# Reordering of the per-block PE and Activation schedules: embedding-group transposes and their copies moved earlier, first-layer ReLU split by half, block loops unrolled by hand

A Trainium2 kernel in raw Bass, reviewed for correctness before it was run.

## The reference

~~~python
import numpy as np
import jax
import jax.numpy as jnp
def _softmax(x, axis=-1):
    return jax.nn.softmax(x, axis=axis)
def _gelu(x):
    return jax.nn.gelu(x, approximate=True)
def _silu(x):
    return jax.nn.silu(x)
def _sigmoid(x):
    return jax.nn.sigmoid(x)
def _layernorm(x, axis=-1, eps=1e-05):
    m = jnp.mean(x, axis=axis, keepdims=True)
    v = jnp.var(x, axis=axis, keepdims=True)
    return (x - m) / jnp.sqrt(v + eps)
def _scatter_add(tgt, idx, src, axis=0):
    return tgt.at[idx].add(src)
def _segment_sum(src, seg, n):
    return jax.ops.segment_sum(src, seg, n)
kernel_name = 'mk_dlrm_tower_d1_rec_r8_07d3df'
def setup_inputs(seed: int=0):
    np.random.seed(seed)
    _w = jnp.asarray
    def _rec_inputs():
        import jax
        import jax.numpy as jnp
        _tk = jax.random.key(seed)
        dense_ctx = jax.random.normal(jax.random.fold_in(_tk, 190), (512, 16), jnp.float32)
        ids = jnp.stack([jax.random.randint(jax.random.fold_in(_tk, 200 + f), (512,), 0, v, jnp.int32) for f, v in enumerate([1250, 125000, 1000, 1000, 12500, 1250, 1250, 1250, 12500, 1250, 1250, 12500, 1000, 1250, 12500, 12500, 1000, 1000, 12500, 1000, 12500, 12500, 1250, 1250, 1000, 1000, 1250])], axis=1)
        tbl_0 = 0.05 * jax.random.normal(jax.random.fold_in(_tk, 500 + 0), (1250, 128), jnp.float32)
        tbl_1 = 0.05 * jax.random.normal(jax.random.fold_in(_tk, 500 + 1), (125000, 128), jnp.float32)
        tbl_2 = 0.05 * jax.random.normal(jax.random.fold_in(_tk, 500 + 2), (1000, 128), jnp.float32)
        tbl_3 = 0.05 * jax.random.normal(jax.random.fold_in(_tk, 500 + 3), (1000, 128), jnp.float32)
        tbl_4 = 0.05 * jax.random.normal(jax.random.fold_in(_tk, 500 + 4), (12500, 128), jnp.float32)
        tbl_5 = 0.05 * jax.random.normal(jax.random.fold_in(_tk, 500 + 5), (1250, 128), jnp.float32)
        tbl_6 = 0.05 * jax.random.normal(jax.random.fold_in(_tk, 500 + 6), (1250, 128), jnp.float32)
        tbl_7 = 0.05 * jax.random.normal(jax.random.fold_in(_tk, 500 + 7), (1250, 128), jnp.float32)
        tbl_8 = 0.05 * jax.random.normal(jax.random.fold_in(_tk, 500 + 8), (12500, 128), jnp.float32)
        tbl_9 = 0.05 * jax.random.normal(jax.random.fold_in(_tk, 500 + 9), (1250, 128), jnp.float32)
        tbl_10 = 0.05 * jax.random.normal(jax.random.fold_in(_tk, 500 + 10), (1250, 128), jnp.float32)
        tbl_11 = 0.05 * jax.random.normal(jax.random.fold_in(_tk, 500 + 11), (12500, 128), jnp.float32)
        tbl_12 = 0.05 * jax.random.normal(jax.random.fold_in(_tk, 500 + 12), (1000, 128), jnp.float32)
        tbl_13 = 0.05 * jax.random.normal(jax.random.fold_in(_tk, 500 + 13), (1250, 128), jnp.float32)
        tbl_14 = 0.05 * jax.random.normal(jax.random.fold_in(_tk, 500 + 14), (12500, 128), jnp.float32)
        tbl_15 = 0.05 * jax.random.normal(jax.random.fold_in(_tk, 500 + 15), (12500, 128), jnp.float32)
        tbl_16 = 0.05 * jax.random.normal(jax.random.fold_in(_tk, 500 + 16), (1000, 128), jnp.float32)
        tbl_17 = 0.05 * jax.random.normal(jax.random.fold_in(_tk, 500 + 17), (1000, 128), jnp.float32)
        tbl_18 = 0.05 * jax.random.normal(jax.random.fold_in(_tk, 500 + 18), (12500, 128), jnp.float32)
        tbl_19 = 0.05 * jax.random.normal(jax.random.fold_in(_tk, 500 + 19), (1000, 128), jnp.float32)
        tbl_20 = 0.05 * jax.random.normal(jax.random.fold_in(_tk, 500 + 20), (12500, 128), jnp.float32)
        tbl_21 = 0.05 * jax.random.normal(jax.random.fold_in(_tk, 500 + 21), (12500, 128), jnp.float32)
        tbl_22 = 0.05 * jax.random.normal(jax.random.fold_in(_tk, 500 + 22), (1250, 128), jnp.float32)
        tbl_23 = 0.05 * jax.random.normal(jax.random.fold_in(_tk, 500 + 23), (1250, 128), jnp.float32)
        tbl_24 = 0.05 * jax.random.normal(jax.random.fold_in(_tk, 500 + 24), (1000, 128), jnp.float32)
        tbl_25 = 0.05 * jax.random.normal(jax.random.fold_in(_tk, 500 + 25), (1000, 128), jnp.float32)
        tbl_26 = 0.05 * jax.random.normal(jax.random.fold_in(_tk, 500 + 26), (1250, 128), jnp.float32)
        _rk = jax.random.fold_in(_tk, 7)
        W_top1 = 0.0521996 * jax.random.normal(jax.random.fold_in(_tk, 801), (367, 512), jnp.float32)
        W_top2 = 0.0441942 * jax.random.normal(jax.random.fold_in(_tk, 802), (512, 256), jnp.float32)
        W_top3 = 0.0625 * jax.random.normal(jax.random.fold_in(_tk, 803), (256, 1), jnp.float32)
        b_top1 = jnp.zeros((512,), jnp.float32)
        b_top2 = jnp.zeros((256,), jnp.float32)
        return (dense_ctx, ids, tbl_0, tbl_1, tbl_2, tbl_3, tbl_4, tbl_5, tbl_6, tbl_7, tbl_8, tbl_9, tbl_10, tbl_11, tbl_12, tbl_13, tbl_14, tbl_15, tbl_16, tbl_17, tbl_18, tbl_19, tbl_20, tbl_21, tbl_22, tbl_23, tbl_24, tbl_25, tbl_26, W_top1, b_top1, W_top2, b_top2, W_top3)
    dense_ctx, ids, tbl_0, tbl_1, tbl_2, tbl_3, tbl_4, tbl_5, tbl_6, tbl_7, tbl_8, tbl_9, tbl_10, tbl_11, tbl_12, tbl_13, tbl_14, tbl_15, tbl_16, tbl_17, tbl_18, tbl_19, tbl_20, tbl_21, tbl_22, tbl_23, tbl_24, tbl_25, tbl_26, W_top1, b_top1, W_top2, b_top2, W_top3 = _rec_inputs()
    def _L0_rec_setup():
        import jax, jax.numpy as jnp
        import numpy as np
        def _tri_indices(num_feas):
            return np.array([i * num_feas + j for j in range(1, num_feas) for i in range(j)], dtype=np.int32)
        key = jax.random.key(seed)
        batch, num_feas, embed_dim = (2048, 27, 128)
        inputs = jax.random.normal(key, (batch, num_feas, embed_dim), dtype=jnp.float32)
        return {'inputs': inputs, 'num_feas': num_feas}
    _L0_rec_all = _L0_rec_setup()
    _L0_rec_in = {k: v for k, v in _L0_rec_all.items() if k in ()}
    del _L0_rec_all
    return {'dense_ctx': dense_ctx, 'ids': ids, 'tbl_0': tbl_0, 'tbl_1': tbl_1, 'tbl_2': tbl_2, 'tbl_3': tbl_3, 'tbl_4': tbl_4, 'tbl_5': tbl_5, 'tbl_6': tbl_6, 'tbl_7': tbl_7, 'tbl_8': tbl_8, 'tbl_9': tbl_9, 'tbl_10': tbl_10, 'tbl_11': tbl_11, 'tbl_12': tbl_12, 'tbl_13': tbl_13, 'tbl_14': tbl_14, 'tbl_15': tbl_15, 'tbl_16': tbl_16, 'tbl_17': tbl_17, 'tbl_18': tbl_18, 'tbl_19': tbl_19, 'tbl_20': tbl_20, 'tbl_21': tbl_21, 'tbl_22': tbl_22, 'tbl_23': tbl_23, 'tbl_24': tbl_24, 'tbl_25': tbl_25, 'tbl_26': tbl_26, 'W_top1': W_top1, 'b_top1': b_top1, 'W_top2': W_top2, 'b_top2': b_top2, 'W_top3': W_top3}
def reference(dense_ctx, ids, tbl_0, tbl_1, tbl_2, tbl_3, tbl_4, tbl_5, tbl_6, tbl_7, tbl_8, tbl_9, tbl_10, tbl_11, tbl_12, tbl_13, tbl_14, tbl_15, tbl_16, tbl_17, tbl_18, tbl_19, tbl_20, tbl_21, tbl_22, tbl_23, tbl_24, tbl_25, tbl_26, W_top1, b_top1, W_top2, b_top2, W_top3):
    import jax
    import jax.numpy as jnp
    def _L0_rec_ref(inputs, num_feas):
        import jax, jax.numpy as jnp
        import numpy as np
        def _tri_indices(num_feas):
            return np.array([i * num_feas + j for j in range(1, num_feas) for i in range(j)], dtype=np.int32)
        dot = jnp.einsum('bnd,bmd->bnm', inputs, inputs)
        idx = jnp.asarray(_tri_indices(num_feas))
        flat = dot.reshape(inputs.shape[0], num_feas * num_feas)
        return flat[:, idx]
    e = jnp.stack([tbl_0[ids[:, 0]], tbl_1[ids[:, 1]], tbl_2[ids[:, 2]], tbl_3[ids[:, 3]], tbl_4[ids[:, 4]], tbl_5[ids[:, 5]], tbl_6[ids[:, 6]], tbl_7[ids[:, 7]], tbl_8[ids[:, 8]], tbl_9[ids[:, 9]], tbl_10[ids[:, 10]], tbl_11[ids[:, 11]], tbl_12[ids[:, 12]], tbl_13[ids[:, 13]], tbl_14[ids[:, 14]], tbl_15[ids[:, 15]], tbl_16[ids[:, 16]], tbl_17[ids[:, 17]], tbl_18[ids[:, 18]], tbl_19[ids[:, 19]], tbl_20[ids[:, 20]], tbl_21[ids[:, 21]], tbl_22[ids[:, 22]], tbl_23[ids[:, 23]], tbl_24[ids[:, 24]], tbl_25[ids[:, 25]], tbl_26[ids[:, 26]]], axis=1)
    z = _L0_rec_ref(e, 27)
    z = z.reshape(z.shape[0], -1)
    h = jnp.concatenate([z, dense_ctx], axis=1)
    h = jnp.maximum(h @ W_top1 + b_top1, 0.0)
    h = jnp.maximum(h @ W_top2 + b_top2, 0.0)
    y = h @ W_top3
    return y
_drawn_inputs = setup_inputs
def setup_inputs(seed=0):
    import zlib
    import numpy as np
    out = dict(_drawn_inputs(seed))
    spreads = {'b_top1': (0.0, 0.1), 'b_top2': (0.0, 0.1)}
    factors = {}
    for name, (base, spread) in spreads.items():
        noise = np.random.default_rng([zlib.crc32(name.encode()), seed]).standard_normal(out[name].shape)
        drawn = base * np.exp(spread * noise) if base else spread * noise
        out[name] = jnp.asarray(drawn.astype(out[name].dtype))
    for name, factor in factors.items():
        out[name] = (out[name] * factor).astype(out[name].dtype)
    return out
~~~

## The kernel before

This version passed the check below.

~~~python
import concourse.bass as bass
import concourse.mybir as mybir
from contextlib import ExitStack
F32 = mybir.dt.float32
F32R = mybir.dt.float32r
I32 = mybir.dt.int32
ALU = mybir.AluOpType
ACT = mybir.ActivationFunctionType
P = 128
BATCH, D, DENSE = 512, 128, 16
H1, H2 = 512, 256
ROWS = [1250, 125000, 1000, 1000, 12500, 1250, 1250, 1250, 12500, 1250, 1250, 12500, 1000, 1250,
        12500, 12500, 1000, 1000, 12500, 1000, 12500, 12500, 1250, 1250, 1000, 1000, 1250]
NF = len(ROWS)
BLOCKS = BATCH // P
TP = 125
SMALL = [f for f in range(NF) if ROWS[f] == 1000] + [f for f in range(NF) if ROWS[f] == 1250][:2]
BIG = [f for f in range(NF) if f not in SMALL]
ORDER = SMALL + BIG
NS = len(SMALL)
CHUNKS = [ROWS[f] // TP for f in SMALL]
MAXCH = max(CHUNKS)
PIECES = [[(0, CHUNKS[t] // 2), (CHUNKS[t] // 2, CHUNKS[t])] if t == 0 else [(0, CHUNKS[t])]
          for t in range(NS)]
PIECE0 = [sum(len(p) for p in PIECES[:t]) for t in range(NS)]
RUN = 4
KINDS = sorted(set(CHUNKS))
DONE = [sum(CHUNKS[:t + 1]) for t in range(NS)]
BYACT = 2
LOWAT = 1
RAWS, SPLITS, HOTS, EBANKS = 4, 3, 14, 3
GROUP = 4
GROUPS = [list(range(q, min(q + GROUP, NF))) for q in range(NS, NF, GROUP)]
EARLY = 2
ALL_GROUPS = range(len(GROUPS))
EMB_USES = (list(range(NS - 1)) + [(0, g) for g in ALL_GROUPS] + [NS - 1]
            + [(c, g) for c in range(1, BLOCKS) for g in ALL_GROUPS])
DVE_COPIES = [(c, ALL_GROUPS[-1]) for c in range(1, BLOCKS)]
USE = {what: n for n, what in enumerate(EMB_USES)}
BLOCK_USES = [NS + (c + 1) * len(GROUPS) for c in range(BLOCKS)]
ND = NF - 1
FOLDS = ND // 2
NPAIR = FOLDS * NF
ZW = NPAIR + DENSE
KCH = [(k, min(P, ZW - k)) for k in range(0, ZW, P)]
LANES = 32
QUADS = P // LANES
GCOLS = LANES // 2 * ND
def pair_rows():
    rows = []
    for k in range(FOLDS):
        for p in range(NF):
            a, b = (p, k + 1) if p <= k else (NF - 1 - p, NF - 1 - k)
            i, j = sorted((ORDER[a], ORDER[b]))
            rows.append(j * (j - 1) // 2 + i)
    return rows + list(range(NPAIR, ZW))
def build(nc, ids, small_ids, tables, dense, w1, b1, w2, b2, w3, out):
    ctx = ExitStack()
    with ctx:
        def sb(name, shape, dt=F32):
            return ctx.enter_context(nc.sbuf_tensor(name, shape, dt))
        def ps(name, shape):
            return ctx.enter_context(nc.psum_tensor(name, shape, F32))
        def sem(name):
            return ctx.enter_context(nc.semaphore(name))
        idx = sb("idx", [P, BLOCKS, NF], I32)
        sids = sb("sids", [TP, RAWS, BATCH], I32)
        raw = sb("raw", [TP, RAWS, MAXCH * D])
        hi = sb("hi", [TP, SPLITS, MAXCH * D], F32R)
        lo = sb("lo", [TP, SPLITS, MAXCH * D], F32R)
        hot = sb("hot", [TP, HOTS, BATCH], F32R)
        square = sb("square", [TP, 2, BATCH])
        negrow = sb("negrow", [TP, len(KINDS), MAXCH])
        rowid = sb("rowid", [TP, len(KINDS), MAXCH])
        ident = sb("ident", [P, P])
        upper = sb("upper", [P, FOLDS, NF])
        got = sb("got", [P, BLOCKS, NF - NS, D])
        et = sb("et", [P, BATCH, NF])
        dots = sb("dots", [P, ND, LANES])
        z = sb("z", [P, BLOCKS, ZW])
        zt = sb("zt", [P, len(KCH), P])
        h1t = sb("h1t", [P, H1 // P, P])
        h2t = sb("h2t", [P, H2 // P, P])
        y = sb("y", [P, BLOCKS])
        w1s = sb("w1s", [P, len(KCH), H1])
        w2s = sb("w2s", [P, H1 // P, H2])
        w3s = sb("w3s", [P, H2 // P])
        b1s = sb("b1s", [P, H1 // P])
        b2s = sb("b2s", [P, H2 // P])
        emb = [ps(f"emb{i}", [P, BATCH]) for i in range(EBANKS)]
        gram = ps("gram", [P, 2, 512])
        hid = [ps(f"hid{i}", [P, 2, 256]) for i in range(2)]
        tail = ps("tail", [P, 512])
        zbank = [tail] * (BLOCKS - 1) + [emb[0]]
        hid2 = [tail[:, 0:P], hid[0][:, 0, P:2 * P]]
        def group_views(c, g):
            slots = GROUPS[g]
            return (et[:, c * P:(c + 1) * P, slots[0]:slots[-1] + 1].rearrange("p b q -> p q b"),
                    emb[USE[c, g] % EBANKS][:, 0:len(slots) * P].rearrange("p (q b) -> p q b", b=P))
        def uses_copied(engine, uses):
            by_dve = sum(what in DVE_COPIES for what in EMB_USES[:uses])
            engine.wait_ge(emb_copied, uses - by_dve)
            if by_dve:
                engine.wait_ge(emb_copied_dve, by_dve)
        def z_lines(c):
            return z[:, c, 0:NPAIR].rearrange("p (k i) -> p k i", i=NF)
        idx_in = sem("idx_in")
        table_in = [sem(f"table_in{n}") for n in range(sum(len(p) for p in PIECES))]
        sids_in = [sem(f"sids_in{t}") for t in range(NS)]
        dense_in = sem("dense_in")
        w1_in, w2_in, vec_in = sem("w1_in"), sem("w2_in"), sem("vec_in")
        filled, consts, rows_made = sem("filled"), sem("consts"), sem("rows_made")
        gram_cleared = sem("gram_cleared")
        hi_made, lo_made = sem("hi_made"), sem("lo_made")
        hot_made, act_hot_made, hot_used = sem("hot_made"), sem("act_hot_made"), sem("hot_used")
        squared, warmed = sem("squared"), sem("warmed")
        emb_full, emb_copied, emb_copied_dve = sem("emb_full"), sem("emb_copied"), sem("emb_copied_dve")
        gathered = [[sem(f"gathered{c}_{g}") for g in range(len(GROUPS))] for c in range(BLOCKS)]
        gram_full, dots_made = sem("gram_full"), sem("dots_made")
        folded, z_made = sem("folded"), sem("z_made")
        zt_full, zt_copied = sem("zt_full"), sem("zt_copied")
        h1_full, h1_made = sem("h1_full"), sem("h1_made")
        h2_full, h2_made, h2_high_made = sem("h2_full"), sem("h2_made"), sem("h2_high_made")
        y_full, y_copied, y_out = sem("y_full"), sem("y_copied"), sem("y_out")
        block = ctx.enter_context(nc.Block())
        @block.sync
        def _(sp):
            sp.dma_start(idx[:, :, :], ids.rearrange("(p c) f -> p c f", c=BLOCKS)).then_inc(idx_in, 16)
            for t in range(NS):
                if t >= RAWS:
                    sp.wait_ge(hot_used, DONE[t - RAWS])
                sp.dma_start(sids[:, t % RAWS, :], small_ids[t, :].partition_broadcast(TP)).then_inc(sids_in[t], 16)
                for n, (a, b) in enumerate(PIECES[t]):
                    sp.dma_start(raw[:, t % RAWS, a * D:b * D],
                                 tables[SMALL[t]].rearrange("(p c) d -> p (c d)", p=TP)[:, a * D:b * D]
                                 ).then_inc(table_in[PIECE0[t] + n], 16)
                if t == RAWS:
                    sp.dma_start(z[:, :, NPAIR:ZW], dense.rearrange("(p c) d -> p c d", c=BLOCKS)).then_inc(dense_in, 16)
                    for n, (k, rows) in enumerate(KCH):
                        sp.dma_start(w1s[0:rows, n, :], w1[k:k + rows, :]).then_inc(w1_in, 16)
                    sp.dma_start(w2s[:, :, :], w2.rearrange("(k p) m -> p k m", p=P)).then_inc(w2_in, 16)
                    sp.dma_start(w3s[:, :], w3).then_inc(vec_in, 16)
                    sp.dma_start(b1s[:, :], b1).then_inc(vec_in, 16)
                    sp.dma_start(b2s[:, :], b2).then_inc(vec_in, 16)
            sp.wait_ge(y_copied, BLOCKS)
            sp.dma_start(out.rearrange("(p c) o -> p (c o)", c=BLOCKS), y[:, :]).then_inc(y_out, 16)
            sp.wait_ge(y_out, 16)
        @block.gpsimd
        def _(pool):
            for n, ch in enumerate(KINDS):
                nc.gpsimd.iota(rowid[:, n, 0:ch], pattern=[[1, ch]], base=0, channel_multiplier=ch,
                               allow_small_or_imprecise_dtypes=True).then_inc(rows_made, 1)
                nc.gpsimd.iota(negrow[:, n, 0:ch], pattern=[[-1, ch]], base=0, channel_multiplier=-ch,
                               allow_small_or_imprecise_dtypes=True).then_inc(rows_made, 1)
            nc.gpsimd.memset(ident[:, :], 0.0).then_inc(filled, 1)
            nc.gpsimd.memset(upper[:, :, :], 0.0).then_inc(filled, 1)
            pool.wait_ge(filled, 2)
            nc.gpsimd.affine_select(out=ident[:, :], in_=ident[:, :], compare_op=ALU.not_equal, fill=1.0,
                                    base=0, pattern=[[-1, P]], channel_multiplier=1).then_inc(consts, 1)
            nc.gpsimd.affine_select(out=upper[:, :, :], in_=upper[:, :, :], compare_op=ALU.is_ge, fill=1.0,
                                    base=0, pattern=[[1, FOLDS], [-1, NF]], channel_multiplier=0).then_inc(consts, 1)
            pool.wait_ge(idx_in, 16)
            for c in range(BLOCKS):
                for g, slots in enumerate(GROUPS):
                    for q in slots:
                        pool.indirect_dma_start(got[:, c, q - NS, :], None, tables[ORDER[q]][:, :],
                                                bass.IndirectOffsetOnAxis(idx[:, c, ORDER[q]:ORDER[q] + 1], 0)
                                                ).then_inc(gathered[c][g], 16)
        @block.scalar
        def _(act):
            def split_high(t):
                if t >= SPLITS:
                    act.wait_ge(hot_used, DONE[t - SPLITS])
                for n, (a, b) in enumerate(PIECES[t]):
                    act.wait_ge(table_in[PIECE0[t] + n], 16)
                    nc.scalar.activation(hi[:, t % SPLITS, a * D:b * D], raw[:, t % RAWS, a * D:b * D],
                                         ACT.Copy).then_inc(hi_made, 1)
            def copy_small(t):
                act.wait_ge(hot_used, DONE[t])
                nc.scalar.activation(et[:, :, t], emb[USE[t] % EBANKS][:, :], ACT.Copy).then_inc(emb_copied, 1)
            def copy_groups(c, which):
                for g in which:
                    act.wait_ge(emb_full, c * len(GROUPS) + g + 1)
                    nc.scalar.activation(*group_views(c, g), ACT.Copy).then_inc(emb_copied, 1)
            def one_hots(t):
                act.wait_ge(sids_in[t], 16)
                for i in range(BYACT):
                    ch, m = CHUNKS[t] - BYACT + i, BYACT * t + i
                    if m == 0:
                        act.wait_ge(warmed, 1)
                    if m >= 2:
                        act.wait_ge(act_hot_made, m - 1)
                    nc.scalar.activation(square[:, m % 2, :], sids[:, t % RAWS, :], ACT.Square,
                                         bias=negrow[:, KINDS.index(CHUNKS[t]), ch:ch + 1]
                                         ).then_inc(squared, 1)
                for i in range(BYACT):
                    n, m = DONE[t] - BYACT + i, BYACT * t + i
                    act.wait_ge(squared, m + 1)
                    if n >= HOTS:
                        act.wait_ge(hot_used, n - HOTS + 1)
                    nc.scalar.activation(hot[:, n % HOTS, :], square[:, m % 2, :], ACT.Relu,
                                         bias=1.0, scale=-1.0).then_inc(act_hot_made, 1)
            def fold_first(c):
                act.wait_ge(dots_made, 2 * c + 1)
                nc.scalar.activation(z_lines(c), dots[:, 0:FOLDS, 0:NF], ACT.Copy).then_inc(folded, 1)
            def relu_1(c):
                for half in range(2):
                    act.wait_ge(h1_full, 2 * c + half + 1)
                    for i in range(2):
                        m = 2 * half + i
                        last = nc.scalar.activation(h1t[:, m, :], hid[half][:, i, 0:P], ACT.Relu,
                                                    bias=b1s[:, m:m + 1])
                    last.then_inc(h1_made, 1)
            def relu_2(c):
                act.wait_ge(h2_full, c + 1)
                nc.scalar.activation(h2t[:, 0, :], hid2[0], ACT.Relu, bias=b2s[:, 0:1]).then_inc(h2_made, 1)
            act.wait_ge(rows_made, 2 * len(KINDS))
            nc.scalar.activation(square[:, 0, 0:1], negrow[:, 0, 0:1], ACT.Square).then_inc(warmed, 1)
            split_high(0)
            one_hots(0)
            for t in range(NS):
                if t + 1 < NS:
                    split_high(t + 1)
                    one_hots(t + 1)
                if t == NS - 1:
                    copy_groups(0, ALL_GROUPS)
                copy_small(t)
            copy_groups(1, ALL_GROUPS[:-1])
            fold_first(0)
            act.wait_ge(vec_in, 48)
            for c in range(1, BLOCKS - 1):
                relu_1(c - 1)
                fold_first(c)
                relu_2(c - 1)
                copy_groups(c + 1, ALL_GROUPS[:-1])
            relu_1(BLOCKS - 2)
            fold_first(BLOCKS - 1)
            relu_2(BLOCKS - 2)
            relu_1(BLOCKS - 1)
            relu_2(BLOCKS - 1)
        @block.vector
        def _(dve):
            nc.vector.memset(gram[:, :, :], 0.0).then_inc(gram_cleared, 1)
            dve.wait_ge(rows_made, 2 * len(KINDS))
            for t in range(NS):
                dve.wait_ge(sids_in[t], 16)
                for ch in range(CHUNKS[t] - BYACT):
                    for n, (a, b) in enumerate(PIECES[t]):
                        if ch == a + LOWAT:
                            dve.wait_ge(hi_made, PIECE0[t] + n + 1)
                            nc.vector.tensor_tensor(
                                lo[:, t % SPLITS, a * D:b * D], raw[:, t % RAWS, a * D:b * D],
                                hi[:, t % SPLITS, a * D:b * D].bitcast(F32), ALU.subtract).then_inc(lo_made, 1)
                    n = DONE[t] - CHUNKS[t] + ch
                    if n >= HOTS:
                        dve.wait_ge(hot_used, n - HOTS + 1)
                    nc.vector.tensor_scalar(hot[:, n % HOTS, :], sids[:, t % RAWS, :],
                                            rowid[:, KINDS.index(CHUNKS[t]), ch:ch + 1], None,
                                            ALU.is_equal).then_inc(hot_made, 1)
            def relu_2_high(c):
                dve.wait_ge(h2_full, c + 1)
                nc.vector.tensor_scalar(h2t[:, 1, :], hid2[1], b2s[:, 1:2], 0.0, ALU.add, ALU.max
                                        ).then_inc(h2_high_made, 1)
            def copy_last_group(c):
                dve.wait_ge(emb_full, (c + 1) * len(GROUPS))
                nc.vector.tensor_copy(*group_views(c, ALL_GROUPS[-1])).then_inc(emb_copied_dve, 1)
            def copy_y(c):
                dve.wait_ge(y_full, c + 1)
                nc.vector.tensor_copy(y[:, c:c + 1], tail[:, H2:H2 + 1]).then_inc(y_copied, 1)
            dve.wait_ge(consts, 2)
            dve.wait_ge(vec_in, 48)
            copy_last_group(1)
            for c in range(BLOCKS):
                dve.wait_ge(gram_full, c + 1)
                if c:
                    dve.wait_ge(z_made, c)
                    dve.wait_ge(folded, c)
                for a, b in ((0, FOLDS), (FOLDS, ND)):
                    nc.vector.transpose(
                        dots[:, a:b, :].rearrange("p j (h g) -> p j h g", h=2),
                        gram[:, :, 0:GCOLS].rearrange("p h (g j) -> p j h g", j=ND)[:, a:b]
                    ).then_inc(dots_made, 1)
                dve.wait_ge(dots_made, 2 * c + 2)
                dve.wait_ge(folded, c + 1)
                nc.vector.copy_predicated(z_lines(c), upper[:, :, :].bitcast(I32),
                                          dots[:, ND - 1:FOLDS - 1:-1, NF - 1::-1]).then_inc(z_made, 1)
                if c:
                    relu_2_high(c - 1)
                if 0 < c < BLOCKS - 1:
                    copy_y(c - 1)
                if c == 1:
                    copy_last_group(c + 1)
                dve.wait_ge(zt_full, c + 1)
                full = len(KCH) - 1
                nc.vector.tensor_copy(zt[:, 0:full, :].rearrange("p n b -> p (n b)"),
                                      zbank[c][:, 0:full * P]).then_inc(zt_copied, 1)
                nc.vector.tensor_copy(zt[0:KCH[-1][1], full, :],
                                      zbank[c][0:KCH[-1][1], full * P:(full + 1) * P]).then_inc(zt_copied, 1)
                if c == BLOCKS - 2:
                    copy_last_group(c + 1)
                if c == BLOCKS - 1:
                    copy_y(c - 1)
            relu_2_high(BLOCKS - 1)
            copy_y(BLOCKS - 1)
        @block.tensor
        def _(pe):
            def look_up(t):
                bank = emb[USE[t] % EBANKS]
                if USE[t] >= EBANKS:
                    uses_copied(pe, USE[t] - EBANKS + 1)
                for n, (a, b) in enumerate(PIECES[t]):
                    for r in range(a, b, RUN):
                        chunks = range(r, min(r + RUN, b))
                        if r == a:
                            pe.wait_ge(hi_made, PIECE0[t] + n + 1)
                        for ch in chunks:
                            act_ch = ch - (CHUNKS[t] - BYACT)
                            if act_ch < 0:
                                pe.wait_ge(hot_made, DONE[t] - CHUNKS[t] - BYACT * t + ch + 1)
                            else:
                                pe.wait_ge(act_hot_made, BYACT * t + act_ch + 1)
                            nc.tensor.matmul(bank[:, :], hi[:, t % SPLITS, ch * D:(ch + 1) * D],
                                             hot[:, (DONE[t] - CHUNKS[t] + ch) % HOTS, :],
                                             start=(ch == 0), stop=False)
                        if r == a:
                            pe.wait_ge(lo_made, PIECE0[t] + n + 1)
                        for ch in chunks:
                            nc.tensor.matmul(bank[:, :], lo[:, t % SPLITS, ch * D:(ch + 1) * D],
                                             hot[:, (DONE[t] - CHUNKS[t] + ch) % HOTS, :],
                                             start=False, stop=(ch == CHUNKS[t] - 1)).then_inc(hot_used, 1)
            def transpose_groups(c, which):
                for g in which:
                    n = USE[c, g]
                    pe.wait_ge(gathered[c][g], 16 * len(GROUPS[g]))
                    if n >= EBANKS:
                        uses_copied(pe, n - EBANKS + 1)
                    for i, q in enumerate(GROUPS[g]):
                        last = nc.tensor.transpose(emb[n % EBANKS][:, i * P:(i + 1) * P],
                                                   got[:, c, q - NS, :], ident[:, :])
                    last.then_inc(emb_full, 1)
            def some_dots(c, quarter):
                if quarter == 0:
                    uses_copied(pe, BLOCK_USES[c])
                    if c:
                        pe.wait_ge(dots_made, 2 * c)
                for g in range(quarter * LANES // 4, (quarter + 1) * LANES // 4):
                    for s in range(QUADS):
                        b = c * P + s * LANES + g
                        last = nc.tensor.matmul(
                            gram[s * LANES:s * LANES + ND, g // 16, g % 16 * ND:(g % 16 + 1) * ND],
                            et[:, b, 0:ND], et[:, b, 1:NF], start=True, stop=True)
                if quarter == 3:
                    last.then_inc(gram_full, 1)
            def transpose_z(c):
                if c == 0:
                    pe.wait_ge(dense_in, 16)
                pe.wait_ge(z_made, c + 1)
                if zbank[c] is not tail:
                    uses_copied(pe, BLOCK_USES[c])
                elif c:
                    pe.wait_ge(y_copied, c)
                for n, (k, rows) in enumerate(KCH):
                    last = nc.tensor.transpose(zbank[c][0:rows, n * P:(n + 1) * P], z[:, c, k:k + rows],
                                               ident[:, :])
                last.then_inc(zt_full, 1)
            def layer_1(c, half):
                if c:
                    pe.wait_ge(h1_made, 2 * (c - 1) + half + 1)
                    if half == 0:
                        pe.wait_ge(h2_high_made, c)
                for i in range(2):
                    m = 2 * half + i
                    for n, (k, rows) in enumerate(KCH):
                        if m == 0 and n != 1:
                            pe.wait_ge(zt_copied, 2 * c + (n > 0) + 1)
                        last = nc.tensor.matmul(hid[half][:, i, 0:P], w1s[0:rows, n, m * P:(m + 1) * P],
                                                zt[0:rows, n, :], start=(n == 0), stop=(n == len(KCH) - 1))
                last.then_inc(h1_full, 1)
            def layer_2(c):
                if c:
                    pe.wait_ge(y_copied, c)
                for half in range(2):
                    pe.wait_ge(h1_made, 2 * c + half + 1)
                    for m in range(H2 // P):
                        for k in range(2 * half, 2 * half + 2):
                            last = nc.tensor.matmul(hid2[m], w2s[:, k, m * P:(m + 1) * P], h1t[:, k, :],
                                                    start=(k == 0), stop=(k == H1 // P - 1))
                last.then_inc(h2_full, 1)
            def layer_3(c):
                pe.wait_ge(h2_made, c + 1)
                pe.wait_ge(h2_high_made, c + 1)
                for k in range(H2 // P):
                    last = nc.tensor.matmul(tail[:, H2:H2 + 1], h2t[:, k, :], w3s[:, k:k + 1],
                                            start=(k == 0), stop=(k == H2 // P - 1))
                last.then_inc(y_full, 1)
            for t in range(NS - 1):
                look_up(t)
            pe.wait_ge(consts, 2)
            transpose_groups(0, ALL_GROUPS)
            look_up(NS - 1)
            pe.wait_ge(gram_cleared, 1)
            transpose_groups(1, ALL_GROUPS[:1])
            for quarter in range(4):
                some_dots(0, quarter)
                if quarter < 3:
                    transpose_groups(1, ALL_GROUPS[quarter + 1:quarter + 2])
                if quarter == 2:
                    transpose_groups(1, ALL_GROUPS[4:])
            pe.wait_ge(w1_in, 16 * len(KCH))
            pe.wait_ge(w2_in, 16)
            pe.wait_ge(vec_in, 48)
            for c in range(1, BLOCKS - 1):
                some_dots(c, 0)
                transpose_z(c - 1)
                some_dots(c, 1)
                layer_1(c - 1, 0)
                some_dots(c, 2)
                layer_1(c - 1, 1)
                some_dots(c, 3)
                layer_2(c - 1)
                transpose_groups(c + 1, ALL_GROUPS[:EARLY])
                layer_3(c - 1)
                if c + 1 < BLOCKS - 1:
                    transpose_groups(c + 1, ALL_GROUPS[EARLY:])
            c = BLOCKS - 1
            transpose_groups(c, ALL_GROUPS[EARLY:-2])
            transpose_z(c - 1)
            transpose_groups(c, ALL_GROUPS[-2:-1])
            layer_1(c - 1, 0)
            transpose_groups(c, ALL_GROUPS[-1:])
            some_dots(c, 0)
            some_dots(c, 1)
            layer_1(c - 1, 1)
            some_dots(c, 2)
            some_dots(c, 3)
            layer_2(c - 1)
            transpose_z(c)
            layer_3(c - 1)
            layer_1(c, 0)
            layer_1(c, 1)
            layer_2(c)
            layer_3(c)
def kernel(**inputs):
    import numpy as np
    import concourse.bacc as bacc
    from concourse.bass_utils import run_bass_kernel_spmd
    given = {name: np.asarray(a) for name, a in inputs.items()}
    ids = given["ids"]
    arrays = {
        "ids": ids,
        "small_ids": ids.reshape(P, BLOCKS, NF).transpose(2, 1, 0).reshape(NF, BATCH)[SMALL],
        "dense": given["dense_ctx"],
        "w1": given["W_top1"][pair_rows()],
        "b1": given["b_top1"].reshape(H1 // P, P).T,
        "w2": given["W_top2"],
        "b2": given["b_top2"].reshape(H2 // P, P).T,
        "w3": given["W_top3"].reshape(H2 // P, P).T,
    }
    for f in range(NF):
        arrays[f"tbl_{f}"] = given[f"tbl_{f}"]
    arrays = {f"in_{k}": np.ascontiguousarray(a) for k, a in arrays.items()}
    nc = bacc.Bacc("TRN2", target_bir_lowering=False, num_devices=1)
    aps = {name[3:]: nc.dram_tensor(name, a.shape, mybir.dt.from_np(a.dtype), kind="ExternalInput").ap()
           for name, a in arrays.items()}
    out = nc.dram_tensor("out_y", (BATCH, 1), F32, kind="ExternalOutput").ap()
    tables = [aps.pop(f"tbl_{f}") for f in range(NF)]
    build(nc, tables=tables, out=out, **aps)
    return run_bass_kernel_spmd(nc, [arrays], core_ids=[0]).results[0]["out_y"]
~~~

## The change

The change replaces the block loops on the tensor and scalar engines with an explicit hand-written order. Embedding-group transposes for blocks 2 and 3 are issued earlier and placed between dot-product quarters and MLP layers, so that the Activation copies of the next block overlap the current block's work. `relu_1` now takes one half at a time, so group copies can go between the two halves. The vector engine's program, the buffers and the arithmetic are untouched.

~~~diff
--- before.py
+++ after.py
@@ -202,16 +202,15 @@
                                          bias=1.0, scale=-1.0).then_inc(act_hot_made, 1)
             def fold_first(c):
                 act.wait_ge(dots_made, 2 * c + 1)
                 nc.scalar.activation(z_lines(c), dots[:, 0:FOLDS, 0:NF], ACT.Copy).then_inc(folded, 1)
-            def relu_1(c):
-                for half in range(2):
-                    act.wait_ge(h1_full, 2 * c + half + 1)
-                    for i in range(2):
-                        m = 2 * half + i
-                        last = nc.scalar.activation(h1t[:, m, :], hid[half][:, i, 0:P], ACT.Relu,
-                                                    bias=b1s[:, m:m + 1])
-                    last.then_inc(h1_made, 1)
+            def relu_1(c, half):
+                act.wait_ge(h1_full, 2 * c + half + 1)
+                for i in range(2):
+                    m = 2 * half + i
+                    last = nc.scalar.activation(h1t[:, m, :], hid[half][:, i, 0:P], ACT.Relu,
+                                                bias=b1s[:, m:m + 1])
+                last.then_inc(h1_made, 1)
             def relu_2(c):
                 act.wait_ge(h2_full, c + 1)
                 nc.scalar.activation(h2t[:, 0, :], hid2[0], ACT.Relu, bias=b2s[:, 0:1]).then_inc(h2_made, 1)
             act.wait_ge(rows_made, 2 * len(KINDS))
@@ -224,21 +223,32 @@
                     one_hots(t + 1)
                 if t == NS - 1:
                     copy_groups(0, ALL_GROUPS)
                 copy_small(t)
+            act.wait_ge(vec_in, 48)
             copy_groups(1, ALL_GROUPS[:-1])
+            copy_groups(2, [0])
             fold_first(0)
-            act.wait_ge(vec_in, 48)
-            for c in range(1, BLOCKS - 1):
-                relu_1(c - 1)
-                fold_first(c)
-                relu_2(c - 1)
-                copy_groups(c + 1, ALL_GROUPS[:-1])
-            relu_1(BLOCKS - 2)
-            fold_first(BLOCKS - 1)
-            relu_2(BLOCKS - 2)
-            relu_1(BLOCKS - 1)
-            relu_2(BLOCKS - 1)
+            copy_groups(2, [1])
+            relu_1(0, 0)
+            relu_1(0, 1)
+            fold_first(1)
+            relu_2(0)
+            copy_groups(2, ALL_GROUPS[2:-1])
+            relu_1(1, 0)
+            copy_groups(3, [0])
+            relu_1(1, 1)
+            copy_groups(3, [1])
+            fold_first(2)
+            relu_2(1)
+            copy_groups(3, [2, 3])
+            relu_1(2, 0)
+            relu_1(2, 1)
+            fold_first(3)
+            relu_2(2)
+            relu_1(3, 0)
+            relu_1(3, 1)
+            relu_2(3)
         @block.vector
         def _(dve):
             nc.vector.memset(gram[:, :, :], 0.0).then_inc(gram_cleared, 1)
             dve.wait_ge(rows_made, 2 * len(KINDS))
@@ -398,49 +408,59 @@
             pe.wait_ge(consts, 2)
             transpose_groups(0, ALL_GROUPS)
             look_up(NS - 1)
             pe.wait_ge(gram_cleared, 1)
-            transpose_groups(1, ALL_GROUPS[:1])
-            for quarter in range(4):
-                some_dots(0, quarter)
-                if quarter < 3:
-                    transpose_groups(1, ALL_GROUPS[quarter + 1:quarter + 2])
-                if quarter == 2:
-                    transpose_groups(1, ALL_GROUPS[4:])
+            transpose_groups(1, [0])
+            some_dots(0, 0)
+            transpose_groups(1, [1])
+            some_dots(0, 1)
+            transpose_groups(1, [2])
+            some_dots(0, 2)
+            transpose_groups(1, [3, 4])
+            some_dots(0, 3)
+            transpose_groups(2, [0, 1])
             pe.wait_ge(w1_in, 16 * len(KCH))
             pe.wait_ge(w2_in, 16)
             pe.wait_ge(vec_in, 48)
-            for c in range(1, BLOCKS - 1):
-                some_dots(c, 0)
-                transpose_z(c - 1)
-                some_dots(c, 1)
-                layer_1(c - 1, 0)
-                some_dots(c, 2)
-                layer_1(c - 1, 1)
-                some_dots(c, 3)
-                layer_2(c - 1)
-                transpose_groups(c + 1, ALL_GROUPS[:EARLY])
-                layer_3(c - 1)
-                if c + 1 < BLOCKS - 1:
-                    transpose_groups(c + 1, ALL_GROUPS[EARLY:])
-            c = BLOCKS - 1
-            transpose_groups(c, ALL_GROUPS[EARLY:-2])
-            transpose_z(c - 1)
-            transpose_groups(c, ALL_GROUPS[-2:-1])
-            layer_1(c - 1, 0)
-            transpose_groups(c, ALL_GROUPS[-1:])
-            some_dots(c, 0)
-            some_dots(c, 1)
-            layer_1(c - 1, 1)
-            some_dots(c, 2)
-            some_dots(c, 3)
-            layer_2(c - 1)
-            transpose_z(c)
-            layer_3(c - 1)
-            layer_1(c, 0)
-            layer_1(c, 1)
-            layer_2(c)
-            layer_3(c)
+            some_dots(1, 0)
+            transpose_z(0)
+            some_dots(1, 1)
+            layer_1(0, 0)
+            some_dots(1, 2)
+            layer_1(0, 1)
+            some_dots(1, 3)
+            layer_2(0)
+            transpose_groups(2, [2, 3])
+            layer_3(0)
+            transpose_groups(2, [4])
+            some_dots(2, 0)
+            transpose_z(1)
+            some_dots(2, 1)
+            layer_1(1, 0)
+            transpose_groups(3, [0])
+            some_dots(2, 2)
+            layer_1(1, 1)
+            transpose_groups(3, [1])
+            some_dots(2, 3)
+            layer_2(1)
+            transpose_groups(3, [2])
+            layer_3(1)
+            transpose_z(2)
+            transpose_groups(3, [3])
+            layer_1(2, 0)
+            transpose_groups(3, [4])
+            some_dots(3, 0)
+            some_dots(3, 1)
+            layer_1(2, 1)
+            some_dots(3, 2)
+            some_dots(3, 3)
+            layer_2(2)
+            transpose_z(3)
+            layer_3(2)
+            layer_1(3, 0)
+            layer_1(3, 1)
+            layer_2(3)
+            layer_3(3)
 def kernel(**inputs):
     import numpy as np
     import concourse.bacc as bacc
     from concourse.bass_utils import run_bass_kernel_spmd
~~~

## The check

The check is the build for the chip, then a run in the instruction-level simulator with its race detector on. The run must end, and the outputs must be finite and agree with the reference within bounds. The ways it can end:

A. it passes
B. a data race: two accesses to the same memory (SBUF, PSUM or DRAM) that nothing orders, a PSUM bank conflict among them
C. a semaphore race: a wait that different increments can meet, or an increment or clear that is not ordered with a wait and can change what the wait sees
D. deadlock or hang: instructions wait on each other for ever, whether the build finds the cycle, the simulator stops, or the run times out
E. NaN or inf turns up in an output or on the way
F. wrong values: finite, but they differ from the reference by more than the check allows
G. a read of memory that was never written or still holds another tile's data, or an access out of bounds
H. the build refuses the kernel: no space, an operand or instruction that the hardware rules do not allow, or a check of the builder such as low-precision accumulation
I. the chip stops the program with an error

## The review, before the run

Only issue order changes, on PE and Activation. The risks are therefore a cyclic wait, a counter that no longer names the intended event, and a buffer reused early.

**Constants.** NS = 10 and there are 5 groups. Bank uses are 0–8 small tables, 9–13 block 0, 14 the last small table, 15–19 block 1, 20–24 block 2, 25–29 block 3. DVE copies uses 19, 24 and 29. `BLOCK_USES` is 15, 20, 25, 30.

**Order of counted events.** `emb_full` is matched by `c * len(GROUPS) + g + 1`, so PE must issue groups in (c, g) order. It does: (1,0) to (1,4), (2,0) to (2,4), (3,0) to (3,4). Activation's copies must follow `EMB_USES` order without the DVE ones, and they do. Its count is 15 after `copy_small(9)`, 19 after block 1, then 20, 21, 23, 24, 25, 27. `h1_made` still rises half by half.

**emb banks (use % 3).** Each new `transpose_groups` position waits for the previous tenant:
- Use 20 waits `emb_copied` ≥ 18; use 21 waits ≥ 19, which covers use 18.
- Use 22 waits 19 and `emb_copied_dve` ≥ 1, which covers use 19. Use 23 waits 20; use 24 waits 21.
- Use 25 waits 22; use 26 waits 23; use 27 waits 23 and DVE ≥ 2, which covers use 24.
- Use 28 waits 24; use 29 waits 25.

In each case the last copy required is exactly the old tenant. `transpose_z(3)` into `emb[0]` waits for all 30.

**Deadlock trace.**
- Activation now does `copy_groups(2, [0])` before `fold_first(0)`. It needs `emb_full` ≥ 11, which PE gives before `some_dots(1, 0)` and without needing the fold. `copy_groups(2, [1])` needs 12, also before it.
- `transpose_z(0)` needs `folded` = 1 through DVE; that fold waits only on `dots_made` from block 0.
- `layer_2(0)` needs `h1_made` = 2, given before `fold_first(1)`. That fold needs `gram_full` = 2, set before `layer_2(0)`.
- Copies (2,2) and (2,3) follow `relu_2(0)`. Their transposes follow `layer_2(0)` and need only 19 and 20 Activation copies and DVE 1.
- DVE's `copy_y(0)` and `copy_last_group(2)` need `layer_3(0)` and `transpose_groups(2, [4])`. The latter needs 21 copies, all earlier. `some_dots(2, 0)` then needs 23 copies and DVE 2.
- In block 2, `relu_1(1, 0)`, (3,0), `relu_1(1, 1)`, (3,1) match PE's `layer_1(1, 0)`, group 0, `layer_1(1, 1)`, group 1. `fold_first(2)` and `relu_2(1)` then meet `gram_full` = 3 and `h2_full` = 2.
- Copies (3,2) and (3,3) need `transpose_z(2)` passed, hence `y_copied` = 2. DVE gives that after `layer_3(1)`, which needs `relu_2(1)`, placed before those copies.
- `some_dots(3, 0)` needs 27 copies and DVE 3. Both precede `relu_1(2, 1)` on their engines' paths, so no loop forms.

This interleaving through blocks 2 and 3 deserves the least trust, and it closes.

**The earlier `act.wait_ge(vec_in, 48)`.** Those DMAs are issued by SP at `t == RAWS`, behind only `hot_used` ≥ `DONE[0]`. They cannot depend on the work now held behind the wait.

**Single buffers.**
- `zt`: `transpose_z(c)` still follows `layer_1(c-1, 1)` on PE, and DVE writes `zt` only after `zt_full`.
- `h1t`: every `layer_1(c, ·)` follows `layer_2(c-1)`.
- `h2t`: every `layer_2(c)` follows `layer_3(c-1)`.
- `gram` and `dots`: guarded by `dots_made` ≥ 2c, and by `z_made` and `folded`.
- `et` and `got`: each location is written once; blocks occupy disjoint ranges.

**PSUM.** `tail` is rewritten only after `y_copied`, `h2_made` and `zt_copied` as needed. `hid[0]` is protected by `h1_made` and `h2_high_made`. Each accumulation group stays inside one function with no other writer in its bank. By the Trainium skill's "PSUM — Partial Sum Buffer", engines sharing a bank and quadrant at once collide; concurrent copies by Activation and DVE use different banks (for example DVE's use 19 in bank 1 against uses 18, 20 and 21 in banks 0, 2 and 0).

**Build, memory and numerics.** There are no new shapes, operands or dtypes. Range slices such as `ALL_GROUPS[2:-1]` give [2, 3]. `EARLY` is merely unused. Every block's dots, layers and output copy still occur once.

Chances: A 95%, B 1.5%, C 0.5%, D 1.5%, E 0.2%, F 0.5%, G 0.3%, H 0.3%, I 0.2%.

Forecast: A

## The result

The version passed the check.

## Which parts matter

Each of these was run through the same check:

- the change without its part at lines 402 to 408 (from `transpose_groups(1, ALL_GROUPS[:1])`) of the kernel before: deadlocked ("DeadlockException: Deadlock detected! / simulate(): machine quiescent with 57 timeline(s) still parked — deadlock: /   core 0 I-1272: parked on DeviceAcquire { device: Engine { engine: PE, component: WAIT_STAGE }, role: OTHER, parts: DeviceParts { mask: 65535, mode: 0 } }")

## Why

The vector engine's program is unchanged, so the new PE and Activation orders must fit each other and the old DVE order. Three places carry the risk.

**The start of block 2's copies.** Activation now runs `copy_groups(2, [0])` before `fold_first(0)`. That copy waits for `emb_full` of 2·5 + 0 + 1 = 11. Block 1's last group brings the count only to 10. The eleventh and twelfth increments come from `transpose_groups(2, [0, 1])`, which PE issues after `some_dots(0, 3)` and before `some_dots(1, 0)`. Those two transposes need 18 and 19 copies in `emb_copied`. Both counts are complete once `copy_groups(1, ALL_GROUPS[:-1])` has finished, and those copies stand before the new wait in Activation's program.

The run with a part left out bears on this place. Both versions of that part issue block 1's groups and block 0's dot quarters in the same order. The only real difference is `transpose_groups(2, [0, 1])`. In that run groups (2,0) and (2,1) are transposed nowhere, because the rest of the new PE order no longer issues them. The run therefore shows that they must be issued; that (2,0) must stand before `transpose_z(0)` is read from the code. Without it, PE's next increment of `emb_full` is in `transpose_groups(2, [2, 3])`, which stands after `layer_2(0)` and so after `transpose_z(0)`. The cycle by code order is then:
- PE at `transpose_z(0)` waits on `pe.wait_ge(z_made, c + 1)` and has not reached that later transpose.
- DVE in trip c = 0 waits on `dve.wait_ge(folded, c + 1)`, before the `copy_predicated` that raises `z_made`.
- Activation waits for `emb_full` 11 in `copy_groups(2, [0])`, before the `fold_first(0)` that raises `folded`.

The simulator reported a deadlock with PE parked. The message names no semaphore, so the cycle is read from the code.

**Bank reuse and the counters.** Uses 15 to 29 are still transposed in ascending order. The waits are cumulative, and `copy_groups` recognises a group only by `c * len(GROUPS) + g + 1`, so that order is essential. `uses_copied` splits each threshold between the two copying engines. For example, use 27 is in bank 0 after use 24, and it needs 23 Activation copies and 2 DVE copies. An increment issued out of (c, g) order would release a copy for another group's transpose (not run).

**The end of block 2's work.** PE runs `layer_2(1)`, group (3,2), `layer_3(1)`, `transpose_z(2)`, group (3,3). Activation runs `relu_2(1)` and then `copy_groups(3, [2, 3])`. `transpose_z(2)` waits for `y_copied` 2, which needs `layer_3(1)`, which needs `h2_made` 2 from `relu_2(1)`. Placing `relu_2(1)` after that copy pair would close a cycle through `emb_full` 19 (not run). As written, `relu_2(1)` comes first.

`some_dots(3, 0)` needs 27 Activation copies and 3 DVE copies. The last Activation copy, (3,3), stands before `relu_1(2, 0)`. The last DVE copy is `copy_last_group(3)` in trip c = 2, after that trip's `zt` copies. It waits for `emb_full` 20, which PE gives in `transpose_groups(3, [4])` just before `some_dots(3, 0)`.

The single buffers keep their guards. Each `transpose_z(c)` still follows `layer_1(c-1, 1)` on PE, and each `layer_2(c)` still follows `layer_3(c-1)`.

The evidence does not settle whether any other part could be left out alone. Nor does it show whether the earlier `act.wait_ge(vec_in, 48)` matters, or whether the new order is faster.

## On a chip

No run on a chip is shown. By the Trainium skill's page "PSUM — Partial Sum Buffer", two engines in one bank and quadrant at once raise an error and can return wrong data; from the code, the copy counts order each reuse of an `emb` bank whatever the engine speeds. The gain from the new order is also open, since no timing is shown.

## The review in hindsight

The forecast was right. The deciding step was the line on `copy_groups(2, [0])`: "It needs `emb_full` ≥ 11, which PE gives before `some_dots(1, 0)` and without needing the fold." The run with the part left out removes that supply, and the twelfth increment, altogether and deadlocks. The bank thresholds for uses 20 to 29 were also worked out and agree with `uses_copied`.

Two statements were loose, though neither changes the conclusion. "Copies (3,2) and (3,3) need `transpose_z(2)` passed" holds only for (3,3), because PE issues `transpose_groups(3, [2])` before `layer_3(1)` and `transpose_z(2)`. "Both precede `relu_1(2, 1)` on their engines' paths" does not fit the DVE copy, since DVE never runs `relu_1`. The right argument is that `copy_last_group(3)` follows the `zt` copies of trip c = 2 and needs only `emb_full` 20.

The review placed the least trust in blocks 2 and 3. The only failing run shown breaks earlier, where block 2's first groups meet block 0's fold.

## What to carry to other kernels

When work is moved earlier on one engine, find the increment its wait needs and check that the producing engine issues it before any wait that depends on what the moved work now delays. Moving a consumer ahead of another step can require moving its producer too; here the program deadlocked with `transpose_groups(2, [0, 1])` left out, and by the code the same cycle would form with it in its old place after `layer_2(0)` (not run). Where one cumulative semaphore identifies many events, compare the issue order on both engines and work out each threshold in numbers.
